# A change to a kernel

A Trainium2 kernel in raw Bass. Each change is traced through the code before it is run; then its result is given, and at the end why.

## The inputs

The reference program's inputs, by name, type and shape:

~~~text
L0_attn_x: float32 [4, 1024, 128]
L0_attn_w_q: float32 [128, 1024]
L0_attn_w_k: float32 [128, 1024]
L0_attn_w_v: float32 [128, 1024]
L0_attn_w_proj: float32 [1024, 128]
L0_attn_b_proj: float32 [128]
L0_attn_ln_gamma: float32 [128]
L0_attn_ln_beta: float32 [128]
L0_ffn_gate_w: float32 [32, 128]
L0_ffn_gate_bias: float32 [32]
L0_ffn_w_gate: float32 [32, 64, 128]
L0_ffn_w_up: float32 [32, 64, 128]
L0_ffn_w_down: float32 [32, 128, 64]
L0_ffn_sh_gate: float32 [128, 128]
L0_ffn_sh_up: float32 [128, 128]
L0_ffn_sh_down: float32 [128, 128]
L1_attn_W_qkv: float32 [128, 384]
L1_attn_b_qkv: float32 [384]
L1_attn_W_out: float32 [128, 128]
L1_attn_b_out: float32 [128]
L1_ffn_Wg: float32 [128, 8]
L1_ffn_bg: float32 [8]
L1_ffn_W1: float32 [8, 128, 512]
L1_ffn_b1: float32 [8, 512]
L1_ffn_W2: float32 [8, 512, 128]
L1_ffn_b2: float32 [8, 128]
L1_ffn_gamma: float32 [128]
L1_ffn_beta: float32 [128]
L2_attn_A_real: float32 [128]
L2_attn_A_imag: float32 [128]
L2_attn_B_real: float32 [128]
L2_attn_B_imag: float32 [128]
L2_attn_C_real: float32 [128]
L2_attn_C_imag: float32 [128]
L2_attn_D: float32 [128]
L2_ffn_w_router: float32 [128, 8]
L2_ffn_b_router: float32 [8]
L2_ffn_w1: float32 [8, 128, 512]
L2_ffn_b1: float32 [8, 512]
L2_ffn_w2: float32 [8, 512, 128]
L2_ffn_b2: float32 [8, 128]
L3_attn_Wq: float32 [128, 256]
L3_attn_bq: float32 [256]
L3_attn_Wk: float32 [128, 256]
L3_attn_bk: float32 [256]
L3_attn_Wv: float32 [128, 256]
L3_attn_bv: float32 [256]
L3_attn_Wg: float32 [128, 256]
L3_attn_bg: float32 [256]
L3_attn_Wo: float32 [256, 128]
L3_attn_bo: float32 [128]
L3_ffn_index_b: int32 [256]
L3_ffn_index_t: int32 [256]
L3_ffn_sw1: float32 [64, 128]
L3_ffn_sb1: float32 [64]
L3_ffn_sw2: float32 [64, 128]
L3_ffn_sb2: float32 [64]
L3_ffn_sw3: float32 [128, 64]
L3_ffn_sb3: float32 [128]
L3_ffn_s_ln_g: float32 [64]
L3_ffn_s_ln_b: float32 [64]
L3_ffn_sg_w: float32 [1, 128]
L3_ffn_sg_b: float32 [1]
L3_ffn_eg_w: float32 [8, 128]
L3_ffn_eg_b: float32 [8]
L3_ffn_exp_bias: float32 [8]
L3_ffn_ew1: float32 [8, 64, 128]
L3_ffn_eb1: float32 [8, 64]
L3_ffn_ew2: float32 [8, 64, 128]
L3_ffn_eb2: float32 [8, 64]
L3_ffn_ew3: float32 [8, 128, 64]
L3_ffn_eb3: float32 [8, 128]
L3_ffn_sel_ln_g: float32 [64]
L3_ffn_sel_ln_b: float32 [64]
~~~

## The kernel

This version passes the check below. Parts that the changes do not touch are left out, as marked.

~~~python
import concourse.bass as bass
from concourse import mybir
from contextlib import ExitStack
F32 = mybir.dt.float32
F16 = mybir.dt.float16
BF16 = mybir.dt.bfloat16
I32 = mybir.dt.int32
U32 = mybir.dt.uint32
ALU = mybir.AluOpType
ACT = mybir.ActivationFunctionType
AX = mybir.AxisListType
P = 128
D = 128
BATCH, SEQ = 4, 1024
TOK = BATCH * SEQ
NT = TOK // P
CH = 512
NCH = TOK // CH
TPC = CH // P
DMA = 16
BLANK = 8
NOWHERE = 65536
ROW = D + 2
class Stage:
    def __init__(self, nc, name):
        self.nc, self.name, self.stack, self.sems = nc, name, ExitStack(), []
# ... lines 27 to 33 left out
    def sb(self, name, shape, dt=F32):
        return self.stack.enter_context(self.nc.sbuf_tensor(f"{self.name}_{name}", shape, dt))
    def ps(self, name, shape, dt=F32):
        return self.stack.enter_context(self.nc.psum_tensor(f"{self.name}_{name}", shape, dt))
    def sem(self, name):
        self.sems.append(self.nc.alloc_semaphore(f"{self.name}_{name}"))
        return self.sems[-1]
    def block(self):
        return self.stack.enter_context(self.nc.Block())
class Chain:
    def __init__(self, eng, sem):
        self.eng, self.sem, self.n = eng, sem, 0
# ... lines 46 to 56 left out
        block = st.block()
        @block.gpsimd
        def _(pool):
            nc.gpsimd.memset(ident[:], 0.0).then_inc(cleared, 1)
            pool.wait_ge(cleared, 1)
            nc.gpsimd.affine_select(out=ident[:], in_=ident[:], compare_op=ALU.not_equal, fill=1.0, base=0,
                                    pattern=[[-1, P]], channel_multiplier=1).then_inc(made, 1)
            pool.wait_ge(made, 1)
def layernorm_stage(nc, ident, x_d, x, xn, xnT):
    NG = 4
# ... lines 67 to 71 left out
        loaded = [st.sem(f"loaded{g}") for g in range(NG)]
        dve_step, var_ready, std_ready, xn_ready = (st.sem(n) for n in ("dve_step", "var_ready", "std_ready", "xn_ready"))
        turned, evacuated = st.sem("turned"), st.sem("evacuated")
        block = st.block()
        @block.sync
        def _(sp):
            for g in range(NG):
                sp.dma_start(x[:, g * GT:(g + 1) * GT, :], rows(x_d)[:, g * GT:(g + 1) * GT, :]).then_inc(loaded[g], DMA)
# ... lines 80 to 99 left out
        def _(pe):
            for g in range(NG):
                pe.wait_ge(xn_ready, g + 1)
                if g >= 2:
                    pe.wait_ge(evacuated, g - 1)
                for t in range(GT):
                    last = nc.tensor.transpose(tp[:, g % 2, t * P:(t + 1) * P], xn[:, g * GT + t, :], ident[:])
                last.then_inc(turned, 1)
# ... lines 108 to 119 left out
def wide_attention_stage(nc, ident, xnT, w_q, w_k, w_v, o_d, sums_d, inv_d, max_d, w_d):
    HD = 64
    heads = P // HD
    groups = w_q.shape[1] // P
    KT = SEQ // P
    NC = SEQ // CH
# ... lines 126 to 134 left out
    SCALE = {"q": HD ** -0.5 * MADE, "k": MADE, "v": MADE}
# ... lines 136 to 144 left out
    BLK = 32
    BLOCKS = P // BLK
    assert w_q.shape[1] == SEQ and NC == 2 and heads == 2 and NI % 2 == 0 and UPC == NPROB
    with Stage(nc, "attn0") as st:
# ... lines 149 to 156 left out
        both = st.sb("both", [P, NC, heads, TPC])
        nmax, nmaxT = st.sb("nmax", [P, NC, BLK], BF16), st.sb("nmaxT", [P, NC, BLK], BF16)
        out = st.sb("out", [P, 2, NC, CH])
        sums, flat, invB = st.sb("sums", [P, CH]), st.sb("flat", [P, NC * heads * CH // P]), st.sb("invB", [P, NC, CH])
        w_in = prob[:].rearrange("p n h q -> p (n h q)")[:, 0:3 * SEQ].rearrange("p (n e) -> p n e", n=3)
# ... lines 162 to 165 left out
        acc = st.ps("acc", [P, CH])
# ... lines 167 to 171 left out
        sums_out, flat_in, inv_out, inv_back, out_stored = (
            st.sem(n) for n in ("sums_out", "flat_in", "inv_out", "inv_back", "out_stored"))
        in_loaded, shift_in = ([st.sem(f"{n}{s}") for s in range(2)] for n in ("in_loaded", "shift_in"))
        shift_out = st.sem("shift_out")
        block = st.block()
        INS = 4
        rows_of = lambda h: slice(h * HD, (h + 1) * HD)
        def iterations(eng, body):
            body(0, 0, True, False)
            with eng.Fori(0, (NI - 2) // 2) as j:
                body(2 * j + 1, 1, False, False)
                body(2 * j + 2, 0, False, False)
            body(NI - 1, 1, False, True)
# ... lines 185 to 360 left out
                def beside(u):
                    n, s, m = item_of(i, slot, u)
                    if not (final and u >= LEAD):
                        look(n, s, m, False)
# ... lines 365 to 416 left out
            def take(i, slot, n):
                what, half = PIECES[n]
                act.wait_ge(made, len(PIECES) * i + n + 1)
                if what == "v":
                    nc.scalar.activation(v[:, slot, half * TPC:(half + 1) * TPC, :], small[:].rearrange("p (t e) -> p t e", t=TPC),
                                         ACT.Copy, scale=SCALE[what]).then_inc(v_ready, 1)
                else:
                    nc.scalar.activation(hi[:, slot, WHICH[what], half * CH:(half + 1) * CH], small[:], ACT.Copy,
                                         scale=SCALE[what]).then_inc(hi_ready, 1)
# ... lines 426 to 473 left out
        def _(dve):
# ... lines 475 to 496 left out
            def invert(i):
                dve.wait_ge(flat_in, DMA * (i + 1))
                V.reciprocal(flat[:], flat[:]).then_inc(inverted, 1)
            def body(i, slot, first, final):
                def beside(u):
                    n, _, m = item_of(i, slot, u)
                    if not (final and u >= LEAD):
                        maximum(n, m)
# ... lines 505 to 540 left out
def narrow_attention_stage(nc, ident, q_d, k_d, v_d, o_d, l_d, max_d, beside):
    HEADS, R = 16, 8
# ... lines 543 to 546 left out
    NG = HEADS // HG
# ... lines 548 to 561 left out
    BLK = 32
# ... lines 563 to 567 left out
    with Stage(nc, "attn1") as st:
# ... lines 569 to 574 left out
        job = beside(st)
        peek = st.ps("peek", [P, NPEEK, PAIR, CH])
        score = st.ps("score", [P, RING, CH])
        acc = st.ps("acc", [P, CH])
        loaded, v_loaded, shift_in = ([st.sem(f"{n}{s}") for s in range(2)] for n in ("loaded", "v_loaded", "shift_in"))
# ... lines 580 to 583 left out
        block = st.block()
# ... lines 585 to 587 left out
        BLOCKS = P // BLK
        def item_beside(i, slot, k):
            return (i + 1, 1 - slot, k - LEAD) if k >= LEAD else (i, slot, k - LEAD + U)
        def iterations(eng, body):
            body(0, 0, True, False)
            with eng.Fori(0, LOOPS) as j:
                body(2 * j + 1, 1, False, False)
                body(2 * j + 2, 0, False, False)
            body(NI - 1, 1, False, True)
        @block.sync
        def _(sp):
            def load(i, slot, first=False):
                b, g = i // NG, i % NG
                for dst, src, order in ((qe, q_d, Q_PARTS), (ke, k_d, K_PARTS)):
                    if first and dst is ke:
                        sp.wait_ge(ones_made, 2 * PAIR)
                    for blk, part in enumerate(order):
                        parts = src[part][bass.ds(g * HG * R, HG * R), bass.ds(b * SEQ, SEQ)].rearrange("(m n r) t -> n r m t", n=PAIR, r=R)
                        for n in range(PAIR):
                            sp.dma_start(dst[n * ROWS + blk * R:n * ROWS + (blk + 1) * R, slot, :, :], parts[n]).then_inc(loaded[slot], DMA)
# ... lines 608 to 662 left out
        def _(pool):
            nc.gpsimd.memset(v[:], 1.0).then_inc(cleared, 1)
            for c in range(NQ):
                nc.gpsimd.memset(nmax[:, c, :], 0.0).then_inc(cleared, 1)
            for half in range(NQ):
                nc.gpsimd.memset(out[:, half, 0:1], 0.0).then_inc(stored[half], 1)
            def hold(n):
                pool.wait_ge(scored, U * (n // SENDS) + LEAD + n % SENDS * (U - LEAD) // SENDS)
            job.run(pool, nc, hold)
# ... lines 672 to 747 left out
        def _(dve):
# ... lines 749 to 754 left out
            def merge(i, c, any_before):
                tiles = slice(c * TPC, (c + 1) * TPC)
# ... lines 757 to 783 left out
def broadcast_rows(vec, n=P):
    return vec.partition_broadcast(n)
def output_projection(nc, name, o_d, sums_d, scale, w, bias, residual, s, beside=None):
    KH = o_d.shape[0] // P
    with Stage(nc, name) as st:
        o = st.sb("o", [P, 2, KH, CH])
        wt = st.sb("wt", [P, KH, D])
        bias_b = st.sb("bias_b", [P, D])
        sums = st.sb("sums", [P, 2, KH, CH]) if sums_d is not None else None
        y = st.sb("y", [P, 2, TPC, D]) if residual else None
        acc = st.ps("acc", [P, 2, TPC, D])
        job = beside(st) if beside else None
        consts, inverted, divided = (st.sem(n) for n in ("consts", "inverted", "divided"))
        o_loaded = [st.sem(f"o_loaded{n}") for n in range(2)]
        projected, summed, biased = st.sem("projected"), st.sem("summed"), st.sem("biased")
        block = st.block()
        def iterations(eng, body):
            body(0, 0, True)
            body(1, 1, True)
            with eng.Fori(1, NCH // 2) as j:
                body(2 * j, 0, False)
                body(2 * j + 1, 1, False)
        @block.gpsimd
        def _(pool):
            if job:
                job.run(pool, nc)
        @block.sync
        def _(sp):
# ... lines 812 to 815 left out
            def load(i, slot, first):
                if not first:
                    sp.wait_ge(projected, i - 1)
                sp.dma_start(o[:, slot, :, :], o_d.rearrange("(k p) t -> p k t", p=P)[:, :, bass.ds(i * CH, CH)]
                             ).then_inc(o_loaded[slot], DMA)
                if sums_d is not None:
                    sp.dma_start(sums[:, slot, :, :], sums_d.rearrange("(k p) t -> p k t", p=P)[:, :, bass.ds(i * CH, CH)]
                                 ).then_inc(o_loaded[slot], DMA)
# ... lines 824 to 841 left out
        def _(dve):
# ... lines 843 to 845 left out
            def divide(i, slot):
                dve.wait_ge(o_loaded[slot], 2 * DMA * ((i - slot) // 2 + 1))
                nc.vector.reciprocal(sums[:, slot, :, :], sums[:, slot, :, :]).then_inc(inverted, 1)
                dve.wait_ge(inverted, i + 1)
                nc.vector.tensor_tensor(o[:, slot, :, :], o[:, slot, :, :], sums[:, slot, :, :], ALU.mult).then_inc(divided, 1)
# ... lines 851 to 865 left out
def project_and_route_stage(nc, ident, o_d, w, bias, s, xnT, router, router_bias, cT_d, beside):
    KH = o_d.shape[0] // P
    E = 32
    PARTS = 3
    with Stage(nc, "out0") as st:
        o = st.sb("o", [P, 2, KH, CH])
        wt, bias_b = st.sb("wt", [P, KH, D]), st.sb("bias_b", [P, D])
# ... lines 873 to 883 left out
        before = st.sb("before", [P, 8, 8])
# ... lines 885 to 887 left out
        acc = st.ps("acc", [P, 2, TPC, D])
# ... lines 889 to 891 left out
        job = beside(st)
        consts, projected, biased, summed = (st.sem(n) for n in ("consts", "projected", "biased", "summed"))
# ... lines 894 to 896 left out
        block = st.block()
        @block.sync
        def _(sp):
            sp.dma_start(wr[:], router).then_inc(router_in, DMA)
            sp.dma_start(router_b[:], broadcast_rows(router_bias)).then_inc(router_in, DMA)
            sp.dma_start(wt[:], w.rearrange("(k p) d -> p k d", p=P)).then_inc(consts, DMA)
            sp.dma_start(bias_b[:], broadcast_rows(bias)).then_inc(consts, DMA)
            job.load(sp)
            for i in range(NCH):
                if i >= 2:
                    sp.wait_ge(projected, i - 1)
# ... lines 908 to 914 left out
        def _(pool):
            nc.gpsimd.memset(before[:], 1.0).then_inc(made, 1)
            nc.gpsimd.tensor_copy(ident16[:], ident[:]).then_inc(made, 1)
            pool.wait_ge(made, 2)
            nc.gpsimd.affine_select(out=before[:], in_=before[:], compare_op=ALU.is_ge, fill=0.0, base=-1,
                                    pattern=[[1, 8], [-1, 8]], channel_multiplier=0).then_inc(made, 1)
        @block.tensor
        def _(pe):
# ... lines 923 to 929 left out
            for i in range(NCH):
                pe.wait_ge(o_loaded[i % 2], DMA * (i // 2 + 1))
                if i >= 2:
                    pe.wait_ge(summed, i - 1)
# ... lines 934 to 937 left out
                last.then_inc(projected, 1)
# ... lines 939 to 947 left out
        def _(act):
            job.root(act, nc)
            act.wait_ge(logits, 1)
            nc.scalar.activation(score[:], lg[:], ACT.Sigmoid).then_inc(scored, 1)
        @block.vector
        def _(dve):
# ... lines 954 to 959 left out
            def take(i):
                dve.wait_ge(projected, i + 1)
                if i >= 2:
                    dve.wait_ge(summed, i - 1)
                V.tensor_tensor(y[:, i % 2, :, :], acc[:, i % 2, :, :], bias_b[:].unsqueeze(1).to_broadcast([P, TPC, D]), ALU.add
                                ).then_inc(biased, 1)
                own = s[:, i * TPC:(i + 1) * TPC, :]
                dve.wait_ge(biased, i + 1)
                V.tensor_tensor(own, own, y[:, i % 2, :, :], ALU.add).then_inc(summed, 1)
# ... lines 969 to 1004 left out
            def weights():
# ... lines 1006 to 1030 left out
            take(2)
            mark_best()
            take(3)
            weights()
            take(4)
            split_weights()
            take(5)
            for k in range(3, 5):
                job.double(k)
            take(6)
            job.double(5)
            take(7)
            for n in range(NT // 8):
                dve.wait_ge(b_turned, n + 1)
                V.tensor_copy(cT[:, n * 8 * P:(n + 1) * 8 * P].rearrange("r (t p) -> r t p", p=P), trb[:, n % 2, :, :]).then_inc(b_copied, 1)
                if n < 2:
                    job.double(6 + n)
# ... lines 1048 to 1113 stand in the diff
    wide = [P, GT, D]
    norm = s_norm or f_norm
    picks = not f_turned and f_d.shape[0] == 2 * TOK
    last_stage = x_out is not None
    with Stage(nc, name) as st:
        f = None if f_turned else st.sb("f", [P, NT, D])
# ... lines 1120 to 1127 left out
        loaded = [st.sem(f"loaded{g}") for g in range(NG)]
        var_in, std_in, factors_in, normed_in, ready_in = (st.sem(f"{n}_in") for n in ("var", "std", "factors", "normed", "ready"))
        var_x, std_x, factors_x, xn_ready = (st.sem(n) for n in ("var_x", "std_x", "factors_x", "xn_ready"))
        summed, gated, x_ready = (st.sem(n) for n in ("summed", "gated", "x_ready"))
        turned, evacuated, stored = (st.sem(n) for n in ("turned", "evacuated", "stored"))
        block = st.block()
# ... lines 1134 to 1136 left out
        def _(sp):
            for g in range(NG):
                for j, dst in enumerate((f, f2) if picks else () if f_turned else (f,)):
                    sp.dma_start(dst[:, grp(g), :], rows(f_d[j * TOK:(j + 1) * TOK, :])[:, grp(g), :]).then_inc(loaded[g], DMA)
                if g == 0 and norm:
                    for t, v in zip((gamma, beta), norm[:2]):
                        sp.dma_start(t[:], broadcast_rows(v)).then_inc(consts, DMA)
# ... lines 1144 to 1153 left out
        def _(dve):
# ... lines 1155 to 1168 left out
            def first(g):
                if not f_turned:
                    dve.wait_ge(loaded[g], (1 + picks) * DMA)
                if picks:
                    V.tensor_tensor(f[:, grp(g), :], f[:, grp(g), :], f2[:, grp(g), :], ALU.add).then_inc(summed, 1)
                    if norm:
                        dve.wait_ge(summed, g + 1)
# ... lines 1176 to 1180 left out
            def scale_and_shift(g):
# ... lines 1182 to 1185 left out
                V.tensor_tensor(into(g), into(g), beta[:].unsqueeze(1).to_broadcast(wide), ALU.add).then_inc(ready_in, 1)
# ... lines 1187 to 1247 left out
        def _(act):
            def first_norm(g):
# ... lines 1250 to 1252 left out
                for t in range(GT):
                    last = nc.scalar.activation(into(g)[:, t, :], into(g)[:, t, :], ACT.Identity, scale=rstd[:, 0, t:t + 1],
                                                bias=shift[:, 0, t:t + 1])
                last.then_inc(normed_in, 1)
            def silu(g):
# ... lines 1258 to 1261 left out
                elif picks:
                    act.wait_ge(summed, g + 1)
                else:
                    act.wait_ge(loaded[g], DMA)
# ... lines 1266 to 1271 left out
            def norm_x(g):
                act.wait_ge(factors_x, g + 1)
                for t in range(GT):
                    last = nc.scalar.activation(s[:, g * GT + t, :], x[:, g * GT + t, :], ACT.Identity, scale=rstd[:, 1, t:t + 1],
                                                bias=shift[:, 1, t:t + 1])
# ... lines 1277 to 1296 left out
def gated_experts_stage(nc, ident, xnT, cT_d, weights, fT):
# ... lines 1298 to 1304 left out
    with Stage(nc, "experts0") as st:
# ... lines 1306 to 1317 left out
        acc = st.ps("acc", [P, CH])
        c_loaded, made, acted, tmp_ready, mixed, h_high, h_split, summed, copied = (
# ... lines 1320 to 1323 left out
        block = st.block()
        def iterations(eng, body):
            body(0, 0, True)
            body(1, 1, False)
            with eng.Fori(1, NCH // 2) as j:
                body(2 * j, 0, False)
                body(2 * j + 1, 1, False)
# ... lines 1331 to 1481 left out
class ExpertWeights:
    LOADS = 3
    def __init__(self, ctx, nc, name, weights_d):
        self.weights_d = weights_d
        E, _, F = weights_d[0].shape
        sb = lambda n, width: ctx.enter_context(nc.sbuf_tensor(f"{name}_{n}", [P, width], F32))
        self.w1, self.b1, self.w2 = (sb(n, E * F) for n in ("w1", "b1", "w2"))
    def load(self, sp, loaded):
        w1_d, b1_d, w2_d, _ = self.weights_d
        sp.dma_start(self.w1[:].rearrange("d (e f) -> d e f", e=w1_d.shape[0]), w1_d.rearrange("e d f -> d e f")).then_inc(loaded, DMA)
        sp.dma_start(self.b1[:], broadcast_rows(b1_d.rearrange("e f -> (e f)"))).then_inc(loaded, DMA)
        sp.dma_start(self.w2[:].rearrange("p (k d) -> p k d", d=D), w2_d.rearrange("e (k p) d -> p (e k) d", p=P)).then_inc(loaded, DMA)
    def load_one(self, sp, e, loaded):
        w1_d, b1_d, w2_d, _ = self.weights_d
        F = w1_d.shape[2]
        own = bass.ds(e * F, F)
# ... lines 1498 to 1501 left out
class RowScatter:
    def __init__(self, st, held, send_d, share_d, xs_d, weights, blank_d=None):
        self.held, self.send_d, self.share_d, self.xs_d, self.weights, self.blank_d = held, send_d, share_d, xs_d, weights, blank_d
        self.share = st.sb("share", [P, 2, NT])
        self.send = st.sb("send", [P, 2, NT], I32)
        self.rows = st.sb("sent_rows", [P, NT, ROW])
        self.loaded, self.sent, self.weights_in = st.sem("send_loaded"), st.sem("sent"), st.sem("weights_in")
        self.copied, self.numbered = st.sem("rows_copied"), st.sem("numbered")
        if blank_d is not None:
            self.blank, self.blank_made, self.blanked = st.sb("blank", [P, BLANK * D]), st.sem("blank_made"), st.sem("blanked")
            self.experts, self.clears = weights.weights_d[0].shape[0], blank_d.shape[0] // (P * BLANK)
    def load(self, sp):
        sp.dma_start(self.send[:], self.send_d[:]).then_inc(self.loaded, DMA)
        sp.dma_start(self.share[:], self.share_d[:]).then_inc(self.loaded, DMA)
# ... lines 1516 to 1524 left out
    def run(self, pool, nc, hold=None):
# ... lines 1526 to 1543 left out
        else:
            pool.wait_ge(self.weights_in, self.weights.LOADS * DMA * self.experts)
            pool.wait_ge(self.blanked, DMA * self.clears)
def dispatch_stage(nc, name, kind, xnT, w, bias, blocks, xs_d, send_d, weight_d, expert_d):
# ... lines 1548 to 1552 left out
    with Stage(nc, name) as st:
        zero = st.sb("zero", [P, blocks // NZ, ROW])
        wr, bias_b = st.sb("wr", [P, E]), st.sb("bias_b", [P, E])
# ... lines 1556 to 1559 left out
        before = st.sb("before", [P, E, E])
        earlier, ones = st.sb("earlier", [P, P]), st.sb("ones", [P, P])
# ... lines 1562 to 1564 left out
        spread = st.sb("spread", [P, E, E])
        slot, kept, send = (st.sb(n, [P, 2, NT]) for n in ("slot", "kept", "send"))
        wsel = st.sb("wsel", [P, 2, NT])
        send_i = st.sb("send_i", [P, 2, NT], I32)
        first_i, first = st.sb("first_i", [P, blocks], I32), st.sb("first", [P, blocks])
# ... lines 1570 to 1576 left out
        block = st.block()
        @block.sync
        def _(sp):
            sp.dma_start(wr[:], w).then_inc(consts, DMA)
            sp.dma_start(bias_b[:], broadcast_rows(bias)).then_inc(consts, DMA)
            sp.wait_ge(zero_made, 2)
            for n in range(NZ):
                sp.dma_start(xs_d.rearrange("(n p r) d -> n p (r d)", n=NZ, p=P)[n], zero[:].rearrange("p r d -> p (r d)")).then_inc(zeroed, DMA)
# ... lines 1585 to 1590 left out
        def _(pool):
# ... lines 1592 to 1594 left out
            nc.gpsimd.iota(first_i[:], [[P, blocks]], base=0, channel_multiplier=0).then_inc(made, 1)
# ... lines 1596 to 1615 left out
        def _(act):
            act.wait_ge(shifted_ready, 1)
            nc.scalar.activation(score[:], shifted[:], ACT.Exp).then_inc(exped, 1)
        @block.vector
        def _(dve):
# ... lines 1621 to 1680 left out
            if capacity:
                link(V.tensor_scalar(send[:], kept[:], -FAR, FAR, ALU.mult, ALU.add))
# ... lines 1683 to 1690 left out
            link(V.reciprocal(red[:], red[:]))
            link(V.tensor_tensor(weight[:], weight[:], per_tok(red), ALU.mult))
            for j in range(2):
                link(V.tensor_scalar(hot[:], rank[:], float(j), None, ALU.is_equal))
                link(V.tensor_tensor(shifted[:], hot[:], weight[:], ALU.mult))
                last = V.reduce_sum(wsel[:, j, :], shifted[:], AX.X)
            last.then_inc(maps_ready, 1)
            link(V.tensor_tensor(past[:], over(first[0:1, :].unsqueeze(2), [1, blocks, E]), end[0:1, :].unsqueeze(1).to_broadcast([1, blocks, E]),
                                 ALU.is_ge))
# ... lines 1700 to 1706 stand in the diff
    UNROLL = 4
    NL = blocks // UNROLL
    assert blocks % UNROLL == 0 and NL >= 3
    with Stage(nc, name) as st:
        x, y = st.sb("x", [P, UNROLL, ROW]), st.sb("y", [P, blocks, D])
        result = st.sb("result", [P, blocks, 2], I32)
        w1, b1, w2 = weights.w1, weights.b1, weights.w2
        b2 = st.sb("b2", [P, E * D])
        expert = st.sb("expert", [1, blocks], I32)
        xT = st.sb("xT", [P, 2, P])
        pre, hid = st.sb("pre", [P, 2, F]), st.sb("hid", [P, 2, F])
        hidT = st.sb("hidT", [P, 2, F])
        xt = st.ps("xt", [P, 2, CH])
        up = st.ps("up", [P, 2, F])
        ht = st.ps("ht", [P, 2, F])
        out = st.ps("out", [P, 2, CH])
# ... lines 1723 to 1734 stand in the diff
                body(blocks - UNROLL + u, u, False, True)
        @block.sync
        def _(sp):
            sp.dma_start(expert[:], expert_d[:]).then_inc(consts, DMA)
# ... lines 1739 to 1745 stand in the diff
                    sp.dma_start(x[:, u, :], xs_d[bass.ds((UNROLL * l + u) * P, P), :]).then_inc(loaded[u], DMA)
        @block.gpsimd
        def _(pool):
            def keep(n):
                pool.wait_ge(loaded[n % UNROLL], DMA * (n // UNROLL + 1))
                nc.gpsimd.tensor_copy(result[:, n, :], x[:, n % UNROLL, D:ROW].bitcast(I32)).then_inc(kept, 1)
            def send(n):
                pool.wait_ge(kept, n + 1)
# ... lines 1754 to 1757 left out
                pool.indirect_dma_start(out=y_d[:, :], out_offset=place, in_=y[:, n, :], in_offset=None,
                                        bounds_check=y_d.shape[0] - 1, oob_is_err=False).then_inc(stored, DMA)
            for n in range(blocks + UNROLL - 1):
                if n < blocks:
                    keep(n)
                if n >= UNROLL - 1:
                    send(n - UNROLL + 1)
            pool.wait_ge(stored, DMA * blocks)
# ... lines 1766 to 1768 left out
        def _(pe):
            mm = nc.tensor.matmul
            def turn_x(n, u, any_before):
                pe.wait_ge(loaded[u], DMA * ((n - u) // UNROLL + 1))
                if any_before:
                    pe.wait_ge(x_copied, n - 1)
                nc.tensor.transpose(xt[:, u % 2, 0:P], x[:, u, 0:D], ident[:]).then_inc(x_turned, 1)
            def project(n, s, any_before):
                e = expert_of(pe, n)
                pe.wait_ge(x_copied, n + 1)
                if any_before:
                    pe.wait_ge(biased, n - 1)
                mm(up[:, s, :], xT[:, s, :], w1[:, bass.ds(e * F, F)], start=True, stop=True).then_inc(projected, 1)
# ... lines 1782 to 1788 left out
            def down(n, s, any_before):
# ... lines 1790 to 1795 left out
                last.then_inc(summed, 1)
            def body(n, u, first, final):
                s = u % 2
                if not (final and u >= UNROLL - 2):
                    turn_x(n + 2, (u + 2) % UNROLL, True)
                if not (final and u == UNROLL - 1):
                    project(n + 1, 1 - s, not (first and u == 0))
                turn_h(n, s, not (first and u < 2))
                if not (first and u == 0):
                    down(n - 1, 1 - s, not (first and u < 3))
            pe.wait_ge(consts, NCONST * DMA)
# ... lines 1807 to 1813 stand in the diff
            def copy_x(n, s, any_before):
                act.wait_ge(x_turned, n + 1)
                if any_before:
                    act.wait_ge(projected, n - 1)
                nc.scalar.activation(xT[:, s, :], xt[:, s, 0:P], ACT.Copy).then_inc(x_copied, 1)
            def body(n, u, first, final):
# ... lines 1820 to 1824 left out
                if not (final and u >= UNROLL - 2):
                    copy_x(n + 2, s, True)
                act.wait_ge(h_turned, n + 1)
                if not (first and u < 2):
                    act.wait_ge(summed, n - 1)
# ... lines 1830 to 1834 left out
        def _(dve):
            V = nc.vector
            def add_bias(n, s, any_before):
                e = expert_of(dve, n)
                dve.wait_ge(projected, n + 1)
                if any_before:
                    dve.wait_ge(gelu_done, n - 1)
                V.tensor_tensor(pre[:, s, :], up[:, s, :], b1[:, bass.ds(e * F, F)], ALU.add).then_inc(biased, 1)
            def finish(n, s):
                e = expert_of(dve, n)
                dve.wait_ge(summed, n + 1)
                V.tensor_tensor(y[:, bass.ds(n, 1), :].rearrange("p a d -> p (a d)"), out[:, s, 0:D], b2[:, bass.ds(e * D, D)],
                                ALU.add).then_inc(y_ready, 1)
            def body(n, u, first, final):
                s = u % 2
                if not (final and u == UNROLL - 1):
                    add_bias(n + 1, 1 - s, not (first and u == 0))
                if not (first and u == 0):
# ... lines 1853 to 1859 stand in the diff
def project_l1(nc, xnT, w_qkv, b_qkv, q_d, k_d, v_d):
    HEADS, HD, GROUP = 16, 8, 4
    CPB = SEQ // CH
    N = 3 * NCH
    SLOTS = 4
    with Stage(nc, "proj1") as st:
        w, b_col, bv_b = st.sb("w", [P, 3 * D]), st.sb("b_col", [P, 2]), st.sb("bv_b", [P, D])
        rest = st.sb("rest", [P, 2, CH])
        part = [st.sb(f"part{n}", [P, 2, TOK], BF16) for n in range(3)]
        v = st.sb("v", [P, NT, D])
        ps = st.ps("ps", [P, SLOTS, CH])
        consts, made, high, rested, middle, low, v_ready, stored = (
            st.sem(n) for n in ("consts", "made", "high", "rested", "middle", "low", "v_ready", "stored"))
        block = st.block()
        @block.sync
        def _(sp):
# ... lines 1876 to 1878 left out
            sp.dma_start(bv_b[:], broadcast_rows(b_qkv[2 * D:3 * D])).then_inc(consts, DMA)
            n = 0
            for b in range(BATCH):
# ... lines 1882 to 1888 left out
                for g in range(HEADS // GROUP):
                    sp.dma_start(v_d[g, cols, :].rearrange("(t p) e -> p t e", p=P),
                                 v[:, b * SEQ // P:(b + 1) * SEQ // P, g * GROUP * HD:(g + 1) * GROUP * HD]).then_inc(stored, DMA)
# ... lines 1892 to 1931 left out
        def _(dve):
# ... lines 1933 to 1945 left out
            def values(c):
                dve.wait_ge(made, 3 * c + 3)
                V.tensor_tensor(v[:, c * TPC:(c + 1) * TPC, :], ps[:, (3 * c + 2) % SLOTS, :].rearrange("p (t e) -> p t e", t=TPC),
                                bv_b[:].unsqueeze(1).to_broadcast([P, TPC, D]), ALU.add).then_inc(v_ready, 1)
# ... lines 1950 to 1957 left out
class SsmPowers:
    LOG = SEQ.bit_length() - 1
    KEPT = 5
    def __init__(self, st, A_r, A_i, B_r, B_i, C_r, C_i, kept_d):
        self.vecs, self.kept_d = (A_r, A_i, B_r, B_i, C_r, C_i), kept_d
        self.par, self.cols = st.sb("par", [P, 6]), st.sb("cols", [P, 13])
        self.kept = st.sb("kept", [P, self.KEPT, SEQ])
        self.tmp, self.tmp2 = st.sb("tmp", [P, SEQ]), st.sb("tmp2", [P, SEQ])
        self.par_in, self.step, self.squared, self.rooted, self.finished, self.stored = (
            st.sem(n) for n in ("par_in", "step", "squared", "rooted", "finished", "stored"))
    def load(self, sp):
        for n, vec in enumerate(self.vecs):
            sp.dma_start(self.par[:, n:n + 1], column(vec)).then_inc(self.par_in, DMA)
    def store(self, sp):
        sp.wait_ge(self.finished, 1)
        sp.dma_start(self.kept_d[:], self.kept[:]).then_inc(self.stored, DMA)
# ... lines 1974 to 1978 left out
        self.V, self.link = nc.vector, Chain(dve, self.step)
        V, link = self.V, self.link
        self.r2, self.none, self.inv, self.c, self.sn, self.t, self.t2, self.r, self.wr, self.wi, self.nsn, self.nwi, self.t3 = (
            self.cols[:, n:n + 1] for n in range(13))
# ... lines 1983 to 2030 left out
        V, link, n = self.V, self.link, 1 << k
# ... lines 2032 to 2035 left out
        link(V.scalar_tensor_tensor(out=Er[:, n:2 * n], in0=Ei[:, 0:n], scalar=self.nsn, in1=tmp[:, 0:n], op0=ALU.mult, op1=ALU.add))
        link(V.scalar_tensor_tensor(out=Ei[:, n:2 * n], in0=Er[:, 0:n], scalar=self.sn, in1=tmp2[:, 0:n], op0=ALU.mult, op1=ALU.add))
# ... lines 2038 to 2045 left out
        V, link, tmp, tmp2 = self.V, self.link, self.tmp, self.tmp2
        Er, Ei, Wr, Wi = (self.kept[:, n, :] for n in range(4))
        link(V.tensor_scalar(tmp[:], Er, self.wr, None, ALU.mult))
        link(V.scalar_tensor_tensor(out=Wr, in0=Ei, scalar=self.nwi, in1=tmp[:], op0=ALU.mult, op1=ALU.add))
        link(V.tensor_scalar(tmp2[:], Ei, self.wr, None, ALU.mult))
        V.scalar_tensor_tensor(out=Wi, in0=Er, scalar=self.wi, in1=tmp2[:], op0=ALU.mult, op1=ALU.add).then_inc(self.finished, 1)
def combine_and_send_stage(nc, ident, x, s, f_d, f_norm, xnT, w, bias, blocks, xs_d, expert_d, weights, powers_d, skip):
    NG = 4
# ... lines 2054 to 2058 left out
    KEPT = SsmPowers.KEPT
    wide = [P, GT, D]
    with Stage(nc, "mix1") as st:
# ... lines 2062 to 2067 left out
        wr, bias_b = st.sb("wr", [P, E]), st.sb("bias_b", [P, E])
# ... lines 2069 to 2072 left out
        before = st.sb("before", [P, E, E])
# ... lines 2074 to 2081 left out
        kept, dd = st.sb("kept", [P, KEPT, SEQ]), st.sb("dd", [P, 1])
# ... lines 2083 to 2087 left out
        loaded = [st.sem(f"loaded{g}") for g in range(NG)]
# ... lines 2089 to 2098 left out
        block = st.block()
# ... lines 2100 to 2337 left out
        def _(act):
# ... lines 2339 to 2352 left out
            def norm_x(g):
                act.wait_ge(factors_x, g + 1)
                for t in range(GT):
                    last = nc.scalar.activation(sent_rows[:, 0, g * GT + t, 0:D], x[:, g * GT + t, :], ACT.Identity, scale=rstd[:, 1, t:t + 1],
                                                bias=shift[:, 1, t:t + 1])
# ... lines 2358 to 2387 left out
def linear_and_shared_stage(nc, ident, xnT, Wq, bq, Wk, bk, Wv, bv, Wg, bg, Wo, bo, s, sw1, sb1, sw2, sb2, sw3, sb3, ln_g, ln_b, f_d):
# ... lines 2389 to 2394 left out
    with Stage(nc, "linattn") as st:
# ... lines 2396 to 2432 left out
        block = st.block()
# ... lines 2434 to 2437 left out
        def _(sp):
            def load(ready, *pairs):
                for dst, src in pairs:
                    sp.dma_start(dst, src).then_inc(ready, DMA)
# ... lines 2442 to 2466 left out
        def _(pe):
            mm = nc.tensor.matmul
            def project(n, p, at, base):
                bank = piece[:, at % 2, :]
# ... lines 2471 to 2578 left out
        def _(act):
            def take_qk(n, p, base):
                act.wait_ge(filled, base + p + 1)
                nc.scalar.activation(qkT[:, n % 2, p // 2, p % 2, :], piece[:, p % 2, :], ACT.Identity,
                                     bias=b_col[:, p // 2, p % 2:p % 2 + 1]).then_inc(emptied, 1)
# ... lines 2584 to 2592 left out
            def copy_group(g):
                act.wait_ge(z_turned, g + 1)
                nc.scalar.activation(zT[0:H, :], late[0:H, :, :].rearrange("h t p -> h (t p)"), ACT.Identity, scale=affine[:, 0:1],
                                     bias=affine[:, 1:2]).then_inc(z_copied, 1)
# ... lines 2597 to 2640 left out
        def _(dve):
# ... lines 2642 to 2654 left out
            def add_bias(g):
                dve.wait_ge(hidden, g + 1)
                V.tensor_tensor(full[:, g % 2, :, :], hid[:], b12[:].unsqueeze(1).to_broadcast([P, TPC, 2 * H]), ALU.add).then_inc(biased, 1)
# ... lines 2658 to 2722 left out
def routed_ffn_stage(nc, ident, xn_d, f_d, index_b, index_t, sg_w, sg_b, eg_w, eg_b, exp_bias, ew1, eb1, ew2, eb2, ew3, eb3,
# ... lines 2724 to 2728 left out
    with Stage(nc, "routed") as st:
# ... lines 2730 to 2740 left out
        before = st.sb("before", [P, E, E])
# ... lines 2742 to 2758 left out
        block = st.block()
# ... lines 2760 to 2792 left out
        def _(pe):
# ... lines 2794 to 2819 left out
            last.then_inc(projected, 1)
# ... lines 2821 to 2836 left out
        def _(act):
# ... lines 2838 to 2845 left out
            act.wait_ge(projected, 1)
# ... lines 2847 to 2913 left out
def recurrent_block_kernel(nc, a, out):
    def scratch(name, shape, dt=F32):
        return nc.dram_tensor(name, shape, dt).ap()
    def inputs(prefix, names):
        return [a[prefix + n] for n in names.split()]
    xn = scratch("xn", [TOK, D])
    f = scratch("f", [TOK, D])
    cT = scratch("cT", [96, TOK], BF16)
    BLOCKS = 2 * TOK // P + 8
    sorted_x, picked = scratch("sorted_x", [BLOCKS * P, ROW]), [scratch(f"picked{n}", [2 * TOK, D]) for n in range(2)]
    send = scratch("send", [P, 2, NT], I32)
    pick_weight, owner = scratch("pick_weight", [P, 2, NT]), scratch("owner", [1, BLOCKS], I32)
    with ExitStack() as ctx:
        ident = ctx.enter_context(nc.sbuf_tensor("identity", [P, P], F32))
        xnT = ctx.enter_context(nc.sbuf_tensor("xnT", [P, TOK], F32))
        x, s = (ctx.enter_context(nc.sbuf_tensor(n, [P, NT, D], F32)) for n in ("x", "s"))
        make_identity(nc, ident)
# ... lines 2931 to 2939 stand in the diff
                             scratch("inv0", [2, 4, CH]), scratch("max0", [2, 2, 8, P], BF16), scratch("w0", [2, P, 3, SEQ], F16))
        powers = scratch("powers", [P, SsmPowers.KEPT, SEQ])
        project_and_route_stage(nc, ident, o0.rearrange("g r t -> (g r) t"), a["L0_attn_w_proj"], a["L0_attn_b_proj"], s, xnT,
                                a["L0_ffn_gate_w"], a["L0_ffn_gate_bias"], cT,
                                lambda st: SsmPowers(st, *inputs("L2_attn_", "A_real A_imag B_real B_imag C_real C_imag"), powers))
        with ExitStack() as held:
            fT = held.enter_context(nc.sbuf_tensor("fT", [P, TOK], F32))
            gated_experts_stage(nc, ident, xnT, cT, inputs("L0_ffn_", "w_gate w_up w_down sh_gate sh_up sh_down"), fT)
            combine_stage(nc, "mix0", ident, x, s, (a["L0_attn_ln_gamma"], a["L0_attn_ln_beta"], 1e-6), fT, True, None, None, None, xnT)
        q1, k1 = scratch("q1", [3, P, TOK], BF16), scratch("k1", [3, P, TOK], BF16)
        v1, o1, sums1 = scratch("v1", [4, TOK, 32]), scratch("o1", [P, TOK]), scratch("sums1", [16, TOK])
        dispatch(1, "top2", BLOCKS, "Wg bg")
        project_l1(nc, xnT, a["L1_attn_W_qkv"], a["L1_attn_b_qkv"], q1, k1, v1)
        with ExitStack() as held:
# ... lines 2954 to 2961 stand in the diff
            combine_and_send_stage(nc, ident, x, s, picked[0], (a["L1_ffn_gamma"], a["L1_ffn_beta"], 1e-5), xnT,
                                   *inputs("L2_ffn_", "w_router b_router"), ROOM, sorted_x[0:ROOM * P, :], owner[:, 0:ROOM], weights, powers,
                                   a["L2_attn_D"])
            sorted_experts(2, ROOM, weights)
        combine_stage(nc, "mix2", ident, x, s, None, picked[1], False, None, None, xn, xnT)
# ... lines 2967 to 2985 left out
~~~

## The check

Each version is built for the chip and then run in the instruction-level simulator with its race detector on. The run must end, and the outputs must be finite and agree with the reference within bounds. A version can fail by a data race, a semaphore race, a deadlock, NaN or inf, wrong values, a read of memory that it has not written, or a refusal by the build. The simulator fills memory that was never written with NaN and refuses most reads of bytes that still belong to an earlier tile. The race detector takes semaphore waits and drains, with what follows from them, as order. Queue order serves between TensorE's matmuls and transposes, except in the row-tile case below; on another engine it does not order a compute instruction's write after an earlier compute instruction's read, whatever the distance. It also counts as data races, when nothing orders them, two engines on one PSUM bank and 32-partition quadrant, reads included; two matmuls from different row tiles of one tiling mode into one bank and quadrant; and two Pool instructions in which different Q7 cores both read or both write the same 16 partitions, the cores being counted from each operand's start partition. A wait on an engine's compute instruction covers its earlier compute instructions. Most reads of SBUF or PSUM bytes last written under another tensor's name are refused, padding included.

## Change 1, to the kernel above

~~~diff
--- before.py
+++ after.py
@@ -1048,66 +1048,6 @@
             for k in range(8, job.LOG):
                 job.double(k)
             job.weigh()
-def divided_projection(nc, name, o_d, sums_d, inv_d, scale, w, bias, s):
-    HEADS = sums_d.shape[0]
-    HD = P // HEADS
-    assert TOK == HD * CH
-    with Stage(nc, name) as st:
-        o, inv, sums = st.sb("o", [P, TOK]), st.sb("inv", [P, TOK]), st.sb("sums", [P, CH])
-        wt, bias_b = st.sb("wt", [P, D]), st.sb("bias_b", [P, D])
-        acc = st.ps("acc", [P, 4, TPC, D])
-        w_in, bias_in, sums_in, inv_out = (st.sem(n) for n in ("w_in", "bias_in", "sums_in", "inv_out"))
-        o_in, inv_in = ([st.sem(f"{n}{i}") for i in range(NCH)] for n in ("o_in", "inv_in"))
-        inverted, scaled, divided, projected, summed = (st.sem(n) for n in ("inverted", "scaled", "divided", "projected", "summed"))
-        block = st.block()
-        @block.sync
-        def _(sp):
-            pieces = lambda a: a.rearrange("h (n t) -> (h n) t", n=HD)
-            sp.dma_start(sums[:], pieces(sums_d)).then_inc(sums_in, DMA)
-            sp.dma_start(wt[:], w).then_inc(w_in, DMA)
-            sp.dma_start(bias_b[:], broadcast_rows(bias)).then_inc(bias_in, DMA)
-            for i in range(NCH // 2):
-                sp.dma_start(o[:, i * CH:(i + 1) * CH], o_d[:, i * CH:(i + 1) * CH]).then_inc(o_in[i], DMA)
-            sp.wait_ge(inverted, 1)
-            sp.dma_start(pieces(inv_d), sums[:]).then_inc(inv_out, DMA)
-            sp.wait_ge(inv_out, DMA)
-            for i in range(NCH):
-                own = slice(i * CH, (i + 1) * CH)
-                sp.dma_start(inv[:, own], inv_d[:, own].unsqueeze(1).to_broadcast([HEADS, HD, CH])).then_inc(inv_in[i], DMA)
-                if i >= NCH // 2:
-                    sp.dma_start(o[:, own], o_d[:, own]).then_inc(o_in[i], DMA)
-        @block.tensor
-        def _(pe):
-            pe.wait_ge(scaled, 1)
-            for i in range(NCH):
-                pe.wait_ge(divided, i + 1)
-                if i >= 4:
-                    pe.wait_ge(summed, i - 3)
-                for t in range(TPC):
-                    last = nc.tensor.matmul(acc[:, i % 4, t, :], o[:, i * CH + t * P:i * CH + (t + 1) * P], wt[:], start=True, stop=True)
-                last.then_inc(projected, 1)
-        @block.vector
-        def _(dve):
-            V = nc.vector
-            def divide(i):
-                dve.wait_ge(o_in[i], DMA)
-                dve.wait_ge(inv_in[i], DMA)
-                own = slice(i * CH, (i + 1) * CH)
-                V.tensor_tensor(o[:, own], o[:, own], inv[:, own], ALU.mult).then_inc(divided, 1)
-            def add_bias(i):
-                dve.wait_ge(projected, i + 1)
-                V.tensor_tensor(s[:, i * TPC:(i + 1) * TPC, :], acc[:, i % 4, :, :], bias_b[:].unsqueeze(1).to_broadcast([P, TPC, D]),
-                                ALU.add).then_inc(summed, 1)
-            dve.wait_ge(sums_in, DMA)
-            V.reciprocal(sums[:], sums[:]).then_inc(inverted, 1)
-            dve.wait_ge(w_in, DMA)
-            V.tensor_scalar(wt[:], wt[:], scale, None, ALU.mult).then_inc(scaled, 1)
-            dve.wait_ge(bias_in, DMA)
-            divide(0)
-            for i in range(NCH):
-                if i + 1 < NCH:
-                    divide(i + 1)
-                add_bias(i)
 def combine_stage(nc, name, ident, x, s, s_norm, f_d, f_turned, f_norm, x_out, xn_d, xnT):
     NG = 4
     GT = NT // NG
@@ -1700,7 +1640,60 @@
             link(V.reduce_sum(owner[:], past[:], AX.X))
             link(V.tensor_scalar(owner[:], owner[:], E - 1.0, None, ALU.min))
             V.tensor_copy(owner_i[:], owner[:]).then_inc(maps_ready, 1)
-def sorted_experts_stage(nc, name, ident, blocks, xs_d, expert_d, weights, y_d):
+class DividedProjection:
+    AT = 4
+    ROUNDS = NT // AT
+    def __init__(self, st, nc, o_d, sums_d, inv_d, scale, w, bias, s):
+        self.nc, self.o_d, self.sums_d, self.inv_d, self.scale, self.w, self.bias, self.s = nc, o_d, sums_d, inv_d, scale, w, bias, s
+        self.heads = sums_d.shape[0]
+        assert TOK == P // self.heads * CH
+        self.o, self.inv, self.sums = st.sb("attn_o", [P, TOK]), st.sb("attn_inv", [P, NCH, CH]), st.sb("attn_sums", [P, CH])
+        self.wt, self.bias_b = st.sb("attn_wt", [P, D]), st.sb("attn_bias", [P, D])
+        self.w_in, self.sums_in, self.inv_out, self.o_in, self.inverted, self.scaled, self.divided, self.projected, self.summed = (
+            st.sem(n) for n in ("w_in", "sums_in", "inv_out", "o_in", "inverted", "scaled", "divided", "proj_done", "proj_summed"))
+        self.inv_in = [st.sem(f"inv_in{n}") for n in range(NCH)]
+    def pieces(self, a):
+        return a.rearrange("h (n t) -> (h n) t", n=P // self.heads)
+    def tiles(self, r):
+        return range(r * self.AT, (r + 1) * self.AT)
+    def load(self, sp):
+        sp.dma_start(self.sums[:], self.pieces(self.sums_d)).then_inc(self.sums_in, DMA)
+        sp.dma_start(self.wt[:], self.w).then_inc(self.w_in, DMA)
+        sp.dma_start(self.bias_b[:], broadcast_rows(self.bias)).then_inc(self.w_in, DMA)
+        sp.dma_start(self.o[:], self.o_d[:]).then_inc(self.o_in, DMA)
+    def spread(self, sp):
+        sp.wait_ge(self.inverted, 1)
+        sp.dma_start(self.pieces(self.inv_d), self.sums[:]).then_inc(self.inv_out, DMA)
+        sp.wait_ge(self.inv_out, DMA)
+        for i in range(NCH):
+            sp.dma_start(self.inv[:, i, :], self.inv_d[:, i * CH:(i + 1) * CH].unsqueeze(1).to_broadcast([self.heads, P // self.heads, CH])
+                         ).then_inc(self.inv_in[i], DMA)
+    def invert(self, dve):
+        V = self.nc.vector
+        dve.wait_ge(self.sums_in, DMA)
+        V.reciprocal(self.sums[:], self.sums[:]).then_inc(self.inverted, 1)
+        dve.wait_ge(self.w_in, 2 * DMA)
+        V.tensor_scalar(self.wt[:], self.wt[:], self.scale, None, ALU.mult).then_inc(self.scaled, 1)
+    def divide(self, dve, i):
+        dve.wait_ge(self.o_in, DMA)
+        dve.wait_ge(self.inv_in[i], DMA)
+        own = slice(i * CH, (i + 1) * CH)
+        self.nc.vector.tensor_tensor(self.o[:, own], self.o[:, own], self.inv[:, i, :], ALU.mult).then_inc(self.divided, 1)
+    def project(self, pe, bank, r):
+        if r == 0:
+            pe.wait_ge(self.scaled, 1)
+            pe.wait_ge(self.divided, NCH)
+        if r >= 2:
+            pe.wait_ge(self.summed, r - 1)
+        for n, t in enumerate(self.tiles(r)):
+            last = self.nc.tensor.matmul(bank[:, n * P:(n + 1) * P], self.o[:, t * P:(t + 1) * P], self.wt[:], start=True, stop=True)
+        last.then_inc(self.projected, 1)
+    def take(self, dve, bank, r):
+        dve.wait_ge(self.projected, r + 1)
+        own = self.tiles(r)
+        self.nc.vector.tensor_tensor(self.s[:, own[0]:own[-1] + 1, :], bank[:].rearrange("p (t d) -> p t d", d=D),
+                                     self.bias_b[:].unsqueeze(1).to_broadcast([P, len(own), D]), ALU.add).then_inc(self.summed, 1)
+def sorted_experts_stage(nc, name, ident, blocks, xs_d, expert_d, weights, y_d, beside=None):
     E = 8
     F = 4 * D
     FT = F // P
@@ -1723,12 +1716,19 @@
         names = ("consts", "x_turned", "x_copied", "projected", "biased", "gelu_done", "h_turned", "h_copied", "summed", "y_ready")
         (consts, x_turned, x_copied, projected, biased, gelu_done, h_turned, h_copied, summed, y_ready) = (st.sem(n) for n in names)
         stored, kept, shared, loaded = st.sem("stored"), st.sem("kept"), st.sem("shared"), [st.sem(f"loaded{u}") for u in range(UNROLL)]
+        job = beside(st) if beside else None
         block = st.block()
         NCONST = 2
-        def iterations(eng, body):
+        def iterations(eng, body, between=None):
             for u in range(UNROLL):
                 body(u, u, True, False)
-            with eng.Fori(1, NL - 1) as j:
+            START = 3 if between else 1
+            for n in range(1, START):
+                for u in range(UNROLL):
+                    body(UNROLL * n + u, u, False, False)
+            if between:
+                between()
+            with eng.Fori(START, NL - 1) as j:
                 for u in range(UNROLL):
                     body(UNROLL * j + u, u, False, False)
             for u in range(UNROLL):
@@ -1739,7 +1739,17 @@
             sp.dma_start(b2[:], broadcast_rows(weights.weights_d[3].rearrange("e d -> (e d)"))).then_inc(consts, DMA)
             for n in range(UNROLL):
                 sp.dma_start(x[:, n, :], xs_d[n * P:(n + 1) * P, :]).then_inc(loaded[n], DMA)
-            with sp.Fori(1, NL) as l:
+            AHEAD = 3 if job else 1
+            if job:
+                job.load(sp)
+            for l in range(1, AHEAD):
+                for u in range(UNROLL):
+                    sp.wait_ge(x_turned, UNROLL * (l - 1) + u + 1)
+                    sp.wait_ge(kept, UNROLL * (l - 1) + u + 1)
+                    sp.dma_start(x[:, u, :], xs_d[(UNROLL * l + u) * P:(UNROLL * l + u + 1) * P, :]).then_inc(loaded[u], DMA)
+                if l == 1:
+                    job.spread(sp)
+            with sp.Fori(AHEAD, NL) as l:
                 for u in range(UNROLL):
                     sp.wait_ge(x_turned, UNROLL * (l - 1) + u + 1)
                     sp.wait_ge(kept, UNROLL * (l - 1) + u + 1)
@@ -1807,7 +1817,12 @@
             turn_x(0, 0, False)
             turn_x(1, 1, False)
             project(0, 0, False)
-            iterations(pe, body)
+            def attention():
+                pe.wait_ge(x_copied, 3 * UNROLL + 2)
+                for n in range(job.ROUNDS):
+                    job.project(pe, xt[:, n % 2, :], n)
+                pe.wait_ge(job.summed, job.ROUNDS)
+            iterations(pe, body, attention if job else None)
             down(blocks - 1, 1, True)
         @block.scalar
         def _(act):
@@ -1853,7 +1868,19 @@
                     finish(n - 1, 1 - s)
             dve.wait_ge(consts, NCONST * DMA)
             add_bias(0, 0, False)
-            iterations(dve, body)
+            def with_division(n, u, first, final):
+                body(n, u, first, final)
+                if isinstance(n, int) and n == 0:
+                    job.invert(dve)
+                elif isinstance(n, int) and 4 <= n < 4 + NCH:
+                    job.divide(dve, n - 4)
+            def attention():
+                for n in range(job.ROUNDS):
+                    job.take(dve, xt[:, n % 2, :], n)
+            if job:
+                iterations(dve, with_division, attention)
+            else:
+                iterations(dve, body)
             finish(blocks - 1, 1)
 def column(vec):
     return vec.rearrange("(p a) -> p a", a=1)
@@ -2931,9 +2958,9 @@
         def dispatch(layer, kind, blocks, names):
             dispatch_stage(nc, f"dispatch{layer}", kind, xnT, *inputs(f"L{layer}_ffn_", names), blocks, sorted_x[0:blocks * P, :], send,
                            pick_weight, owner[:, 0:blocks])
-        def sorted_experts(layer, blocks, weights):
+        def sorted_experts(layer, blocks, weights, beside=None):
             sorted_experts_stage(nc, f"experts{layer}", ident, blocks, sorted_x[0:blocks * P, :], owner[:, 0:blocks], weights,
-                                 picked[layer - 1])
+                                 picked[layer - 1], beside)
         layernorm_stage(nc, ident, a["L0_attn_x"].rearrange("b t d -> (b t) d"), x, s, xnT)
         o0 = scratch("o0", [8, P, TOK])
         wide_attention_stage(nc, ident, xnT, *inputs("L0_attn_", "w_q w_k w_v"), o0, scratch("sums0", [2, 4, CH]),
@@ -2954,8 +2981,9 @@
             weights = ExpertWeights(held, nc, "experts1", inputs("L1_ffn_", "W1 b1 W2 b2"))
             narrow_attention_stage(nc, ident, q1, k1, v1, o1, sums1, scratch("max1", [2, 2, 16, P], BF16),
                                    lambda st: RowScatter(st, s, send, pick_weight, sorted_x, weights, picked[1]))
-            divided_projection(nc, "out1", o1, sums1, scratch("inv1", [16, TOK]), D ** -0.5, a["L1_attn_W_out"], a["L1_attn_b_out"], s)
-            sorted_experts(1, BLOCKS, weights)
+            inv1 = scratch("inv1", [16, TOK])
+            sorted_experts(1, BLOCKS, weights, lambda st: DividedProjection(st, nc, o1, sums1, inv1, D ** -0.5, a["L1_attn_W_out"],
+                                                                            a["L1_attn_b_out"], s))
         ROOM = 5 * TOK // 4 // P
         with ExitStack() as held:
             weights = ExpertWeights(held, nc, "experts2", inputs("L2_ffn_", "w1 b1 w2 b2"))
~~~

### Trace

**Step 1, the diff in order.**
- Hunk 1 removes `divided_projection`: its SBUF tensors, its PSUM `acc`, its semaphores and its own Stage.
- Hunk 2 adds the class `DividedProjection`: five SBUF tensors (`attn_o`, `attn_inv`, `attn_sums`, `attn_wt`, `attn_bias`), nine semaphores plus eight `inv_in`, and no PSUM. `sorted_experts_stage` gains `beside`.
- Hunk 3 makes `job`, and gives `iterations` a static START and a `between`.
- Hunk 4 peels SP trips l=1 and l=2 and adds `job.load` and `job.spread`.
- Hunk 5 has PE run eight rounds into `xt[:, n % 2, :]` after block 11.
- Hunk 6 has DVE run `invert`, `divide` and `take`.
- Hunks 7 and 8 change the calls. `inv1` is now named before the call.

**Step 2, the removed stage.** Its waits leave together with its own semaphores; no printed line outside it uses them. It wrote `s`, all 32 tiles. The new `take` writes `s[:, own[0]:own[-1] + 1, :]` for r=0..7, tiles 0-3 up to 28-31, so all 32 again. `RowScatter` receives `s` in the attn1 stage, before this one; in the experts stage no printed line reads `s`. Order between stages lies in the left-out Stage lines, on which the removed stage also relied for `o1` and `s`.

**Step 3, names and shapes.** Nine targets are unpacked from nine names. "proj_done" and "proj_summed" avoid the stage's "projected" and "summed". With 16 heads, `P // self.heads` is 8, and 8 * 512 = 4096 = TOK. `pieces` gives [128, 512]. `inv[:, i, :]` is [128, 512] and its source is broadcast to [16, 8, 512], the same element order as the removed DMA. `bank[:]` rearranges 512 columns to [128, 4, 128], which matches `len(own)` = 4.

**Step 4, space.** Per partition the base is 512 + 3 * 16384 = 49664, and the weights add 49152. The stage has x 2080, y 36864, result 576, b2 4096, expert 288, xT 1024, pre and hid 8192, hidT 4096: 57216. The job has 16384 + 16384 + 2048 + 512 + 512 = 35840. The sum is 191872 bytes, against about 208 KiB (212992) that the Trainium skill's SBUF page gives as usable: roughly 20 KiB spare. PSUM stays at xt, up, ht, out, two banks each, eight in all.

**Step 5, the trip ranges.** BLOCKS = 64 + 8 = 72, so NL = 18. PE and DVE run bodies 0-3, then 4-11 statically, then `between`, then Fori 3..16, then 68-71. ACT's call is in left-out lines; if it passes only a body, START is 1 and blocks 4-67 run in its loop, the same sequence. SP peels l=1,2 and loops 3..17. For layer 2, `job` is None: START=1, AHEAD=1, both peels empty, and `job.spread` is never reached.

**Step 6, which blocks trigger DVE work?** `isinstance(n, int) and n == 0` fires after body(0). `4 <= n < 4 + NCH` fires for n=4..11, so `divide(0)` to `divide(7)`. The loop variable is not a plain int, and the final 68-71 fall outside. `divided` ends at 8, which `pe.wait_ge(self.divided, NCH)` asks for.

**Step 7, can SP and DVE block each other?** SP issues `job.load` first. At l=1 it waits for x_turned 1..4 and kept 1..4. Turn_x(3) is in PE body(1), keep(3) precedes Pool's send(0). It loads blocks 4-7 and only then runs `spread`, which waits `inverted` 1. DVE sets that after body(0), needing only sums_in 16, already issued. DVE's first stall is divide(0) after body(4); body(4) calls add_bias(5) and finish(3), whose block 5 input was loaded at l=1 before `spread`. So inv_in[0] arrives regardless. At l=2 SP needs x_turned 8 and kept 8; keep(7) follows send(3), which presumably needs finish(3), inside DVE body(4) before the stall. No cycle appears here.

**Step 8, the rendezvous at block 12.** PE body(11) has done turn_x(13), project(12), turn_h(11), down(10). Turn_x(13) needs block 13 from l=3, u=1, which waits x_turned 10, turn_x(9) in body(7), and kept 10: keep(9) follows send(5), with finish(5) in DVE body(6). DVE body(11) does add_bias(12) and finish(10), both fed by PE body(11). PE then waits `x_copied` 3*4+2 = 14, that is copies 0-13. ACT makes copy_x(13) in body(11), needing x_turned 14 and projected 12, both passed. It can get there without anything after `attention`. DVE enters `take` after divide(7). Both sides meet.

**Step 9, does a job matmul overwrite an `xt` bank still being read?** Blocks 12 and 13 are turned already and sit in banks 0 and 1. The wait on 14 covers ACT's reads of both, so neither is lost. Rounds 0 and 1 fill banks 0 and 1. Round 2 rewrites bank 0 after `summed` 1, take(0). Round 7 rewrites bank 1 after `summed` 6, take(5). DVE reads after `projected` r+1, set on the round's fourth matmul; the Trainium skill states that PE matmuls complete in program order. While PE writes one bank, DVE reads the other.

**Step 10, after the rounds.** `pe.wait_ge(job.summed, job.ROUNDS)` waits for 8 before turn_x(14) writes bank 0. ACT's copy_x(14) waits x_turned 15, so it comes behind that write. Each round's four `start=True` matmuls write disjoint 128-column pieces of a bank; the skill's PSUM page says that start clears written-bits, not data, and none accumulates. The earlier quarters survive.

**Step 11, the SBUF hazards of the job.** `sums` is loaded, inverted in place after sums_in 16, and stored by SP after `inverted`. The inverse is read back after `inv_out` 16. Each inv_in has one DMA. `wt` and `bias_b` share w_in, but the wait is for the full 32. `o` is scaled in place per slice after o_in 16, and PE reads after all 8. `take` reads `bias_b`, covered by that same DVE wait in `invert`. DVE rewrites none of these after another read, so the rule on writes after reads finds no pair.

**Step 12, operands and the unseen.** `take` has one PSUM input and one SBUF input, fp32, all starting at partition 0; `divide` has two SBUF inputs from quadrant 0. The matmul's operands are in SBUF. `expert_of` lies in left-out lines; eight more static bodies call it more often on PE and DVE, and its register use cannot be seen. Static n was already passed to it for blocks 0-3.

**Step 13, weighing.** No fault followed from the printed lines. The riskiest new access is round 0 writing `xt` bank 0 over a transposed block; `pe.wait_ge(x_copied, 3 * UNROLL + 2)` closes it, and `pe.wait_ge(job.summed, job.ROUNDS)` closes the return. What remains is the unseen register use. The forecast is a pass.

Verdict before the run: it passes the check (chance of passing: 88 in 100).

### Result

The version passed the check. It also gave the right result on a Trainium2 chip.

## Why change 1 passed

A near version failed with a data race:

~~~text
PsumBankConflict: PSUM bank conflict (core 0): PE WRITE(experts1_xt) and the earlier Activation READ(experts1_xt) both use PSUM bank 1, partitions 0-31, and nothing orders them: the earlier instruction is Activation instruction #2387 and engine PE is only synchronized with Activation instructions through #2386.
Prior Instruction I-13825 : ACT Activation wait:S[experts1_projected]>=R[Activation_tmp_13799] out=[dt.float32@experts1_xT_set+128:[[256, 128], [1, 128]]] in=[dt.float32@experts1_xt_set+512:[[1024, 128], [1, 128]], 0, 1, 0] func=ActivationFunctionType.Copy  update:S[experts1_x_copied]++1
[cut]
~~~

From that version to this one:

~~~diff
--- before.py
+++ after.py
@@ -1642,6 +1642,6 @@
             V.tensor_copy(owner_i[:], owner[:]).then_inc(maps_ready, 1)
 class DividedProjection:
-    AT = 3
-    ROUNDS = -(-NT // AT)
+    AT = 4
+    ROUNDS = NT // AT
     def __init__(self, st, nc, o_d, sums_d, inv_d, scale, w, bias, s):
         self.nc, self.o_d, self.sums_d, self.inv_d, self.scale, self.w, self.bias, self.s = nc, o_d, sums_d, inv_d, scale, w, bias, s
@@ -1656,5 +1656,5 @@
         return a.rearrange("h (n t) -> (h n) t", n=P // self.heads)
     def tiles(self, r):
-        return range(r * self.AT, min(NT, (r + 1) * self.AT))
+        return range(r * self.AT, (r + 1) * self.AT)
     def load(self, sp):
         sp.dma_start(self.sums[:], self.pieces(self.sums_d)).then_inc(self.sums_in, DMA)
@@ -1687,10 +1687,10 @@
             pe.wait_ge(self.summed, r - 1)
         for n, t in enumerate(self.tiles(r)):
-            last = self.nc.tensor.matmul(bank[:, (n + 1) * P:(n + 2) * P], self.o[:, t * P:(t + 1) * P], self.wt[:], start=True, stop=True)
+            last = self.nc.tensor.matmul(bank[:, n * P:(n + 1) * P], self.o[:, t * P:(t + 1) * P], self.wt[:], start=True, stop=True)
         last.then_inc(self.projected, 1)
     def take(self, dve, bank, r):
         dve.wait_ge(self.projected, r + 1)
         own = self.tiles(r)
-        self.nc.vector.tensor_tensor(self.s[:, own[0]:own[-1] + 1, :], bank[:, P:(len(own) + 1) * P].rearrange("p (t d) -> p t d", d=D),
+        self.nc.vector.tensor_tensor(self.s[:, own[0]:own[-1] + 1, :], bank[:].rearrange("p (t d) -> p t d", d=D),
                                      self.bias_b[:].unsqueeze(1).to_broadcast([P, len(own), D]), ALU.add).then_inc(self.summed, 1)
 def sorted_experts_stage(nc, name, ident, blocks, xs_d, expert_d, weights, y_d, beside=None):
@@ -1819,6 +1819,8 @@
             project(0, 0, False)
             def attention():
+                pe.wait_ge(x_copied, 3 * UNROLL + 2)
                 for n in range(job.ROUNDS):
                     job.project(pe, xt[:, n % 2, :], n)
+                pe.wait_ge(job.summed, job.ROUNDS)
             iterations(pe, body, attention if job else None)
             down(blocks - 1, 1, True)
~~~

The easiest place to break is the loan of `xt` to the projection. When `between` runs, PE has already issued `turn_x(13)` into bank 1, and ACT's `copy_x(13)` may still be reading it. `pe.wait_ge(x_copied, 3 * UNROLL + 2)` waits for 14 copies, blocks 0 to 13, so both banks are drained before a job matmul writes.

The near version lacked that line. It moved the matmuls to columns from `(n + 1) * P`, clear of the 128 columns that hold the turned block. The message shows ACT reading `experts1_xt_set+512` for 128 columns, the second bank, with PE writing the same bank and PE synchronized with ACT only through #2386, one instruction short of #2387. Disjoint columns do not help: the PSUM page states that two engines on one bank and quadrant collide whichever bytes they touch, and the check counts this as a data race. That the read is `copy_x(13)` and the write the second round is likely; the message prints no block number.

On the way back, `pe.wait_ge(job.summed, job.ROUNDS)` keeps `turn_x(14)` off bank 0, which DVE's `take` of round 6 reads, and `turn_x(15)` off bank 1, which the last `take`, of round 7, reads. The near version lacked it too, but its message does not reach that place.

The trace in hindsight. Steps 8 to 10 decided it: the count of 14 copies, the alternation of banks under `summed`, and the final wait for 8 rounds. Step 7 has a false reason: "DVE's first stall is divide(0) after body(4)". Before that, `invert` after body(0) already waits on `sums_in` and `w_in`; these loads stand ahead of the l=1 trip in SP's order, so no cycle follows. Step 13 names the wrong access: `project(12)` in PE body(11) already waited for 13 copies, blocks 0 to 12, so bank 0 was free for round 0, and the open read was `copy_x(13)` in bank 1, which round 1 writes. Step 7's "presumably" about `finish(3)` and `send(3)` leans on left-out lines of `send`. Step 2 left the order between stages, and step 12 the registers of `expert_of`, to lines not printed; the pass settles both for this build, and the reported chip run gave the right result.

To carry over. When a second job borrows a PSUM bank in mid-pipeline, count which reads and writes of that bank and quadrant by another engine are still open at the hand-over and at the return, and require a wait, or an order that follows from waits and drains, for each of them; disjoint columns of the bank do not replace it.
